# A change to a kernel

A Trainium2 kernel in raw Bass. Each change is traced through the code before it is run; then its result is given, and at the end why.

## The inputs

From the reference program:

~~~python
kernel_name = 'mk_gnn_ffn_d4_gnn_r16_c83fb4'
~~~

The reference program's inputs, by name, type and shape:

~~~text
x: float32 [3125, 256]
src: int32 [50000]
dst: int32 [50000]
edge_attr_256: float32 [50000, 256]
L0_gnn_W: float32 [256, 256]
L0_gnn_b: float32 [256]
L0_ffn_Wr: float32 [256, 8]
L0_ffn_W1s: float32 [256, 1024]
L0_ffn_b1s: float32 [1024]
L0_ffn_W2s: float32 [1024, 256]
L0_ffn_b2s: float32 [256]
L0_ffn_W1p: float32 [8, 256, 1024]
L0_ffn_b1p: float32 [8, 1024]
L0_ffn_W2p: float32 [8, 1024, 256]
L0_ffn_b2p: float32 [8, 256]
L1_gnn_W1: float32 [256, 512]
L1_gnn_b1: float32 [512]
L1_gnn_bn_gamma: float32 [512]
L1_gnn_bn_beta: float32 [512]
L1_gnn_W2: float32 [512, 256]
L1_gnn_b2: float32 [256]
L1_gnn_ln_w: float32 [256]
L1_gnn_ln_b: float32 [256]
L1_gnn_gn_w: float32 [256]
L1_gnn_gn_b: float32 [256]
L1_gnn_gn_ms: float32 [256]
L1_ffn_router_w: float32 [32, 256]
L1_ffn_router_b: float32 [32]
L1_ffn_W1: float32 [32, 256, 64]
L1_ffn_b1: float32 [32, 64]
L1_ffn_W2: float32 [32, 64, 256]
L1_ffn_b2: float32 [32, 256]
L2_gnn_W_s: float32 [256, 256]
L2_gnn_W_t: float32 [256, 256]
L2_gnn_W_attn: float32 [1, 256]
L2_gnn_W_fc: float32 [256, 256]
L2_gnn_b_fc: float32 [256]
L2_ffn_gate_w: float32 [256, 16]
L2_ffn_gate_b: float32 [16]
L2_ffn_w1: float32 [16, 256, 512]
L2_ffn_b1: float32 [16, 512]
L2_ffn_w2: float32 [16, 512, 256]
L2_ffn_b2: float32 [16, 256]
L2_ffn_gamma: float32 [256]
L2_ffn_beta: float32 [256]
L3_gnn_W: float32 [256, 256]
L3_gnn_attn_l: float32 [4, 64]
L3_gnn_attn_r: float32 [4, 64]
L3_ffn_W_fx: float32 [256, 512]
L3_ffn_b_fx: float32 [512]
L3_ffn_W_x: float32 [256, 512]
L3_ffn_b_x: float32 [512]
L3_ffn_W_slice: float32 [64, 64]
L3_ffn_b_slice: float32 [64]
L3_ffn_W_q: float32 [64, 64]
L3_ffn_W_k: float32 [64, 64]
L3_ffn_W_v: float32 [64, 64]
L3_ffn_W_out: float32 [512, 256]
L3_ffn_b_out: float32 [256]
L3_ffn_temperature: float32 [1, 8, 1, 1]
~~~

## The kernel

This version passes the check below. Parts that the changes do not touch are left out, as marked.

~~~python
from contextlib import ExitStack
import numpy as np
import concourse.bass as bass
import concourse.mybir as mybir
F32 = mybir.dt.float32
I32 = mybir.dt.int32
U32 = mybir.dt.uint32
BF16 = mybir.dt.bfloat16
F16 = mybir.dt.float16
ALU = mybir.AluOpType
ACT = mybir.ActivationFunctionType
AXX = mybir.AxisListType.X
ENG = mybir.EngineType
N = 3125
D = 256
T = 25
PT = 125
# ... lines 18 to 27 left out
    def n(self, count):
        assert 0 < count <= self.total, (count, self.total)
        return self.sem, self.base + count * self.step
# ... lines 31 to 43 left out
    def n(self, k):
        return self.marks[k % len(self.marks)].n(k // len(self.marks) + 1)
# ... lines 46 to 55 left out
class Kit:
    def __init__(self, nc, ctx, a, out):
# ... lines 58 to 62 left out
        self.bank = [ctx.enter_context(nc.psum_tensor(f"bank{i}", [128, 512], F32)) for i in range(8)]
        self.met = self.semaphore("met")
        self.own_v = Own(self.semaphore("own_v"))
# ... lines 66 to 71 left out
        self.ident = self.cst[:, 0:128]
        self.tri = self.cst[:, 128:256]
        self.ones = self.cst[:, 256:384]
        self.iota = self.cst[:, 384:512]
# ... lines 76 to 78 left out
        self.X = sb("X", [PT, T * D])
# ... lines 80 to 95 left out
        self.mv = sb("mv", [128, T * 2])
        self.sd = sb("sd", [128, T])
        self.rs = sb("rs", [128, T])
# ... lines 99 to 125 left out
    def g(self, cols, dt=F32):
        o = self.g_at
        self.g_at += cols
        assert self.g_at <= self.g_size, self.g_at
        x = self.small[:, o:o + cols]
        return x if dt is F32 else x.bitcast(dt)
    def mark(self, total, step=1, keep=False, kind="sig"):
        spare = self.spare[kind]
        phys = spare.pop(0) if spare and not keep else [self.semaphore(kind), 0]
        m = Mark(phys[0], phys[1], total, step)
        phys[1] += total * step
        if not keep:
            self.open.append((kind, phys))
        self.every.append(m)
        return m
# ... lines 141 to 160 left out
    def xt(self, t):
        return self.X[:, t * D:(t + 1) * D]
    def values(self, etype, ap, hi):
        _, vals = self.nc.values_load_multi_w_load_instructions(
            ap, engines=(etype,), min_val=0, max_val=hi,
            skip_runtime_bounds_check_because="tile numbers are sums of comparisons, bounded by the shapes")
# ... lines 167 to 175 left out
    def __init__(self, K, etype, table, hi, length=EP):
        self.K, self.etype, self.table, self.hi, self.length = K, etype, table, hi, length
# ... lines 178 to 181 left out
def ln_tile(K, v, t, src, last=None):
    v.bn_stats(K.st[0:PT, 6 * t:6 * t + 6], src).then_inc(*K.own_v.up)
    v.wait_ge(*K.own_v.all)
    v.bn_aggr(K.mv[0:PT, 2 * t:2 * t + 2], K.st[0:PT, 6 * t:6 * t + 6]).then_inc(*(last or K.own_v).up)
class LnStats:
    def __init__(self, K, fresh=False):
        self.K = K
        self.var, self.root = (K.mark(1) if fresh else None), K.mark(1)
    def scalar(self, a):
        K = self.K
# ... lines 192 to 194 left out
        a.activation(K.sd[0:PT, :], var, ACT.Sqrt, bias=K.epsT[0:PT, 0:1]).then_inc(*self.root.up)
    def vector(self, v):
        K = self.K
        v.wait_ge(*self.root.n(1))
        v.reciprocal(K.rs[0:PT, :], K.sd[0:PT, :]).then_inc(*K.own_v.up)
        v.wait_ge(*K.own_v.all)
def ln_apply(K, v, t, o, src=None):
    return v.tensor_scalar(o, K.xt(t) if src is None else src, K.mv[0:PT, 2 * t:2 * t + 1], K.rs[0:PT, t:t + 1],
                           ALU.subtract, ALU.mult)
class Group:
    def __init__(self, K, n, C, TP, wt, al, slot, row):
        self.K, self.n, self.C, self.TP, self.wt, self.slot, self.row = K, n, C, TP, wt, slot, row
# ... lines 207 to 213 left out
    def vector(self, v, val):
        K, n, C, TP, own = self.K, self.n, self.C, self.TP, self.K.own_v
# ... lines 216 to 221 left out
        v.tensor_tensor(ohv, val.unsqueeze(1).broadcast_to([PT, n, C]), K.iota[0:PT, 0:n].unsqueeze(2).broadcast_to([PT, n, C]),
                        ALU.is_equal).then_inc(*own.up)
# ... lines 224 to 253 left out
        v.tensor_tensor(scv, scv, off[0:PT, 0:n].unsqueeze(2).broadcast_to([PT, n, C]), ALU.add).then_inc(*own.up)
# ... lines 255 to 274 left out
        if n * TP <= n * C:
            ge = sc[:, 0:n * TP].rearrange("p (k i) -> p k i", i=n)
            v.wait_ge(*own.all)
            v.tensor_tensor(ge, K.iotaT[:, 0:TP].unsqueeze(2).broadcast_to([128, TP, n]),
                            tbe[:, 0:n].unsqueeze(1).broadcast_to([128, TP, n]), ALU.is_ge).then_inc(*own.up)
# ... lines 280 to 290 left out
        K, n, b = self.K, self.n, self.K.bank[7]
# ... lines 292 to 296 left out
        self.K, self.oh, self.sc, self.x = K, oh, sc, x
# ... lines 298 to 307 left out
        own = self.K.own_v
# ... lines 309 to 338 left out
        own, b = self.K.own_v, self.K.bank[7]
# ... lines 340 to 362 left out
        own = self.K.own_v
# ... lines 364 to 377 left out
        K = self.K
# ... lines 379 to 381 left out
class Sort:
# ... lines 383 to 385 left out
        self.K = K
# ... lines 387 to 417 left out
        K, a = self.K, self.K.a
# ... lines 419 to 430 left out
        K = self.K
# ... lines 432 to 441 left out
    def vector(self, v, edges):
        K, own, r = self.K, self.K.own_v, self.rank
# ... lines 444 to 474 left out
        for c in range(EC):
            if c >= 6:
                v.wait_ge(*self.deg.n(c - 5))
            v.tensor_scalar(self.ohl[c % 6][:, 0:PT], self.iota16[:, 0:PT], r.lf[:, c:c + 1], None, ALU.is_equal).then_inc(*self.oneh.up)
# ... lines 479 to 497 left out
        for e in range(self.NP):
# ... lines 499 to 503 left out
            v.tensor_scalar(self.pl[e % 4][1], self.iota16[:, 0:128], r.pf[:, c:c + 1], self.hi[:, c:c + 1],
                            ALU.is_equal, ALU.mult).then_inc(*self.place.up)
            if e == 12:
                edges.vector(v)
            if e % 10 == 5:
                t = e // 10
                if t < T:
                    if t >= 2:
                        v.wait_ge(*self.flipped.n(t - 1))
                    ln_apply(K, v, t, self.xn[t % 2][0:PT, :]).then_inc(*self.normed.up)
# ... lines 514 to 530 left out
    def tensor(self, p):
        K = self.K
# ... lines 533 to 539 left out
        for e in range(self.NP):
# ... lines 541 to 544 left out
            if e % 10 == 7 and e // 10 < T:
# ... lines 546 to 550 left out
                p.transpose(K.bank[2 + t % 2][:, 128:128 + PT], self.xn[t % 2][0:PT, 128:256], K.ident[0:PT, 0:PT]).then_inc(*self.flipped.up)
# ... lines 552 to 559 left out
    def scalar(self, a):
        K = self.K
# ... lines 562 to 565 left out
        a.activation(self.degs[0:PT, 0:T], K.bank[6][0:PT, 0:T], ACT.Sqrt, bias=K.ones[0:PT, 0:1]).then_inc(*self.root_d.up)
        a.wait_ge(*self.ready.n(1))
        for i in range(T + 1):
# ... lines 569 to 573 left out
            if i >= 1:
                t = i - 1
                a.wait_ge(*self.product.n(t + 1))
                a.activation(self.acc[0:PT, t * D:(t + 1) * D], K.bank[4 + t % 2][0:PT, 0:D], ACT.Copy, scale=K.dis[0:PT, t:t + 1]).then_inc(*self.stored.up)
    def gpsimd(self, g):
        K = self.K
# ... lines 580 to 592 left out
        self.K, self.sort = K, sort
# ... lines 594 to 598 left out
        K = self.K
# ... lines 600 to 603 left out
        K, own, r = self.K, self.K.own_v, self.rank
# ... lines 605 to 651 left out
        self.K, self.sort = K, sort
# ... lines 653 to 655 left out
        K = self.K
# ... lines 657 to 668 left out
class EdgeRows:
# ... lines 670 to 672 left out
        self.K, self.sort = K, sort
# ... lines 674 to 684 left out
        K, own, r = self.K, self.K.own_v, self.sort.rank
# ... lines 686 to 706 left out
    def sync_last(self, s):
        s.wait_ge(*self.cleared.n(1))
        s.dma_start(self.K.eaS[128 * EC:128 * NTE, :].rearrange("(k p) d -> p k d", p=128),
                    self.zero.unsqueeze(1).broadcast_to([128, NTE - EC, D])).then_inc(*self.last.up)
    def blanks(self, g):
        K = self.K
# ... lines 713 to 720 left out
        K = self.K
# ... lines 722 to 727 left out
        K = self.K
# ... lines 729 to 741 left out
class Project:
    def __init__(self, K, n_stores, fresh=False):
        self.K = K
# ... lines 745 to 749 left out
    def normalize(self, v, t):
        if t >= 2:
            v.wait_ge(*self.flipped.n(t - 1))
        ln_apply(self.K, v, t, self.xn[t % 2][0:PT, :]).then_inc(*self.normed.up)
    def transpose(self, p, t):
        K = self.K
        p.wait_ge(*self.normed.n(t + 1))
        if t >= 2:
            p.wait_ge(*self.turned.n(t - 1))
        p.transpose(K.bank[t % 2][:, 0:PT], self.xn[t % 2][0:PT, 0:128], K.ident[0:PT, 0:PT])
        p.transpose(K.bank[t % 2][:, 128:128 + PT], self.xn[t % 2][0:PT, 128:256], K.ident[0:PT, 0:PT]).then_inc(*self.flipped.up)
# ... lines 761 to 775 left out
class EdgeSum:
    RG, RO, LAG = 8, 4, 3
    def __init__(self, K, acc, edge_rows=None, beside=None):
        self.K, self.acc, self.edge_rows, self.beside = K, acc, edge_rows, beside
# ... lines 780 to 788 left out
        K = self.K
# ... lines 790 to 801 left out
    def vector(self, v):
        K, acc = self.K, self.acc
        at = Offsets(K, ENG.DVE, K.wiD, 24 * 256)
        for i in range(1, NTE + self.LAG):
            if i <= NTE:
# ... lines 807 to 809 left out
                v.tensor_scalar(self.oh[k % self.RO][:, 0:PT], K.iota[:, 0:PT], K.locD[:, k:k + 1], None, ALU.is_equal).then_inc(*self.oneh.up)
# ... lines 811 to 843 left out
class L0Out:
    def __init__(self, K, acc, t_b):
        self.K, self.acc, self.t_b = K, acc, t_b
    def vector(self, v):
        K, own = self.K, self.K.own_v
        v.wait_ge(*self.t_b)
        for t in range(T):
# ... lines 851 to 853 left out
            v.scalar_tensor_tensor(out=K.xt(t), in0=at, scalar=0.0, in1=K.xt(t), op0=ALU.max, op1=ALU.add).then_inc(*own.up)
            v.wait_ge(*own.all)
            ln_tile(K, v, t, K.xt(t))
class Moe:
    def __init__(self, K, layer, E, top, F, NT, key, router, rbias, ecols, shared=False, post=None, side=None):
        self.K, self.layer, self.E, self.top, self.F, self.NT, self.ecols, self.shared = K, layer, E, top, F, NT, ecols, shared
        self.key, self.router, self.rbias, self.post, self.side = key, router, rbias, post, side
        g = K.g
        self.hc, self.nch, self.w2off, self.C = min(128, F), (F + 127) // 128, 2 * F, T * top
        C = self.C
        K.w_at, K.g_at = 0, 0
        self.w2 = self.nch * D
        self.RW, self.LH, self.LS, self.RT = (6, 2, 4, 3) if self.nch == 1 else (3, 1, 3, 3)
        self.w2s = K.W(E * self.w2)
# ... lines 868 to 871 left out
        self.n_w = (E + self.step - 1) // self.step
        self.every = max(1, (T - 1) // self.n_w)
        self.rw, self.rb, self.b1, self.b2 = g(2 * E), g(E), g(E * self.nch), g(D)
        self.t_rw, self.t_rb, self.t_b1, self.t_b2 = K.ticket(), K.ticket(), K.ticket(), K.ticket()
        if shared:
            self.b1s = g(8)
            self.t_ws, self.t_b1s, self.t_wb = K.ticket(), K.ticket(), K.ticket()
        self.weights = K.dma(self.n_w, keep=True)
        self.ch, self.wA, self.wB = g(C), g(T), g(T)
        self.wt = g(64)
# ... lines 882 to 887 stand in the diff
        self.xT = [g(256) for _ in range(2)]
        self.lg = g(T * E)
        self.HALF = 13
        if shared:
            self.hsh = [g(8 * 128) for _ in range(2)]
            self.ysh = g(D)
# ... lines 894 to 899 left out
        K.g_at = kept[1]
        self.group = Group(K, E, C, 64, self.wt, g, self.si[0:PT, :], self.ri[0:PT, :])
# ... lines 902 to 905 left out
        if top == 2:
            self.gap, self.ratio = K.mark(1), K.mark(1)
        K.close()
        K.g_at = kept[1]
# ... lines 910 to 919 left out
        self.e_flip, self.e_turn, self.e_bias = K.mark(NT), K.mark(NT), K.mark(NT)
        self.e_hid, self.e_act = ([K.mark(NT) for _ in range(self.nh)] for _ in range(2))
        self.e_y, self.e_yc = K.mark(NT), K.mark(NT)
        self.y_out = K.ring(self.RY2, NT)
        K.close()
# ... lines 925 to 937 stand in the diff
        if layer == 2:
# ... lines 939 to 944 stand in the diff
        load(s, self.t_rw, self.rw, a[self.router])
        load(s, self.t_rb, self.rb[0:PT, :], a[self.rbias])
        if self.shared:
            load(s, self.t_ws, self.ws, a["L0_ws"])
            load(s, self.t_b1s, self.b1s, a["L0_b1s"])
            load(s, self.t_wb, K.wb[:, :], a["L0_b2s"])
        load(s, self.t_b1, self.b1[0:self.hc, :], a[self.key + "b1"])
        load(s, self.t_b2, self.b2[0:E, :], a[self.key + "b2"])
        for t in range(T):
            s.wait_ge(*self.normed.n(t + 1))
            i = t // self.every
            if t % self.every == min(1, self.every - 1) and i < self.n_w:
                lo, hi = i * self.step, min((i + 1) * self.step, E)
# ... lines 958 to 965 left out
    def scores_vector(self, v):
        K, E = self.K, self.E
# ... lines 968 to 970 left out
        for i in range(T + 3):
            if i < T:
# ... lines 973 to 975 left out
                ln_apply(K, v, i, self.xn[i % 4][0:PT, :]).then_inc(*self.normed.up)
            if i >= 3 and self.shared:
# ... lines 978 to 982 left out
                v.tensor_tensor(K.xt(t), K.xt(t), self.ysh[0:PT, :], ALU.add).then_inc(*K.own_v.up)
# ... lines 984 to 986 left out
    def choose(self, v, lo, hi):
        K, E, own = self.K, self.E, self.K.own_v
        n = hi - lo
        lg = self.lg[0:PT, lo * E:hi * E].rearrange("p (t e) -> p t e", e=E)
# ... lines 991 to 993 left out
        v.tensor_tensor(lg, K.bank[6 + (lo > 0)][0:PT, 0:n * E].rearrange("p (t e) -> p t e", e=E),
                        self.rb[0:PT, :].unsqueeze(1).broadcast_to([PT, n, E]), ALU.add).then_inc(*own.up)
        v.wait_ge(*own.all)
        for t in range(lo, hi):
            v.max(out=self.m8[0:PT, 8 * t:8 * t + 8], in_=self.lg[0:PT, t * E:(t + 1) * E]).then_inc(*own.up)
        v.wait_ge(*own.all)
        for t in range(lo, hi):
            v.max_index(out=self.i8[0:PT, 8 * t:8 * t + 8], in_max=self.m8[0:PT, 8 * t:8 * t + 8],
                        in_values=self.lg[0:PT, t * E:(t + 1) * E]).then_inc(*own.up)
        v.wait_ge(*own.all)
    def scores_flip(self, p, t):
        K = self.K
# ... lines 1006 to 1008 left out
        p.transpose(K.bank[t % 2][:, 0:PT], self.xn[t % 4][0:PT, 0:128], K.ident[0:PT, 0:PT])
        p.transpose(K.bank[t % 2][:, 128:128 + PT], self.xn[t % 4][0:PT, 128:256], K.ident[0:PT, 0:PT]).then_inc(*self.flipped.up)
    def scores_tensor(self, p):
        K, E, F = self.K, self.E, self.F
# ... lines 1013 to 1016 left out
        for t in range(T + 1):
            if t < T:
# ... lines 1019 to 1030 left out
                at = t % self.HALF * E
# ... lines 1032 to 1047 left out
        K = self.K
# ... lines 1049 to 1065 left out
    def scores_gelu(self, a, t, hf):
# ... lines 1067 to 1069 left out
        for j in range(4):
            f = 4 * hf + j
            ins = a.activation(self.hsh[t % 2][:, f * 128:f * 128 + PT], self.K.bank[3 + hf][:, j * 128:j * 128 + PT], ACT.Gelu, bias=self.b1s[:, f:f + 1])
        ins.then_inc(*self.gelu[hf].up)
    def group_vector(self, v):
        K, own, top, E = self.K, self.K.own_v, self.top, self.E
        m83 = self.m8[0:PT, :].rearrange("p (t c) -> p t c", c=8)
        i83 = self.i8[0:PT, :].rearrange("p (t c) -> p t c", c=8)
        wA, wB, tmpf = self.wA[0:PT, :], self.wB[0:PT, :], self.tmpf
        v.tensor_copy(self.ch[0:PT, :].rearrange("p (t k) -> p t k", k=top), i83[:, :, 0:top]).then_inc(*own.up)
        if top == 2:
            v.tensor_tensor(wA, m83[:, :, 1], m83[:, :, 0], ALU.subtract).then_inc(*self.gap.up)
        v.tensor_copy(self.iota16, K.iota).then_inc(*own.up)
        v.memset(self.si, 0).then_inc(*own.up)
        if top == 2:
            v.wait_ge(*self.ratio.n(1))
            v.tensor_scalar(wA, wB, 1.0, None, ALU.add).then_inc(*own.up)
            v.wait_ge(*own.all)
            v.reciprocal(wA, wA).then_inc(*own.up)
            v.wait_ge(*own.all)
            v.tensor_tensor(wB, wB, wA, ALU.mult).then_inc(*own.up)
        self.group.vector(v, self.ch[0:PT, :])
        pf, kf = self.group.pf, self.group.kf
        for c in range(self.C):
# ... lines 1094 to 1096 left out
            v.tensor_scalar(self.ohp[c % 4][0:PT, :], self.iota16[0:PT, :], pf[0:PT, c:c + 1], None, ALU.is_equal)
            v.tensor_scalar(ohk[0:PT, 0:64], self.iota16[0:PT, 0:64], kf[0:PT, c:c + 1], float(c // top), ALU.is_equal, ALU.mult)
            v.tensor_scalar(ohk[0:PT, 64:128], self.iota16[0:PT, 0:64], kf[0:PT, c:c + 1], K.tokf[:, 0:1],
                            ALU.is_equal, ALU.mult).then_inc(*self.placed.up)
# ... lines 1101 to 1115 left out
    def group_scalar(self, a):
        if self.top == 2:
            a.wait_ge(*self.gap.n(1))
            a.activation(self.wB[0:PT, :], self.wA[0:PT, :], ACT.Exp).then_inc(*self.ratio.up)
# ... lines 1120 to 1126 left out
        K = self.K
# ... lines 1128 to 1137 left out
    def expert_vector(self, v):
        K, NT, nh, hc, nch = self.K, self.NT, self.nh, self.hc, self.nch
        at = Offsets(K, ENG.DVE, self.wi2, (self.E - 1) * nch, 64)
        v.wait_ge(*self.t_b1)
        for i in range(NT + self.LS):
            if i < NT:
                off = at.at(i)
# ... lines 1145 to 1156 stand in the diff
        K, NT, nh, nch, hc, F = self.K, self.NT, self.nh, self.nch, self.hc, self.F
        at = Offsets(K, ENG.PE, self.wiB, (self.E - 1) * self.w2, 64)
        p.wait_ge(*self.weights.all)
        for i in range(NT + self.LS):
            if i < NT:
                p.wait_ge(*self.rows_in.n(i))
                if i >= 2:
                    p.wait_ge(*self.e_turn.n(i - 1))
                p.transpose(K.bank[i % 2][:, 0:128], self.xg[i % self.RX][:, 0:128], K.ident)
                p.transpose(K.bank[i % 2][:, 128:256], self.xg[i % self.RX][:, 128:256], K.ident).then_inc(*self.e_flip.up)
# ... lines 1167 to 1195 left out
    def expert_scalar(self, a):
        K, NT, nh, hc = self.K, self.NT, self.nh, self.hc
        at = Offsets(K, ENG.Activation, self.wi1, (self.E - 1) * self.ecols, 64)
        for k in range(self.RW):
            self.expert_weights(a, at, k)
        for i in range(NT + self.LS + 1):
# ... lines 1202 to 1206 left out
            if self.LH <= i < NT + self.LH:
# ... lines 1208 to 1211 left out
                for hf in range(nh):
                    a.wait_ge(*self.e_hid[hf].n(k + 1))
                    for j in range(self.nb):
                        f = 4 * hf + j
                        ins = a.activation(self.hT[k % self.RT][0:hc, f * 128:(f + 1) * 128], self.hidden(k, hf)[0:hc, j * 128:j * 128 + 128],
                                           ACT.Gelu if self.layer == 0 else ACT.Relu, bias=self.bsel[k % self.RB][0:hc, f:f + 1])
# ... lines 1218 to 1220 left out
            if i > self.LS:
                k = i - self.LS - 1
                a.wait_ge(*self.e_yc.n(k + 1))
                a.dma_start(K.ytabs[self.layer][k * 128:(k + 1) * 128, :], self.ysb[k % self.RY2]).then_inc(*self.y_out.up(k))
        for k in range(NT - self.RY2, NT):
            a.wait_ge(*self.y_out.n(k))
    def combine_gpsimd(self, g):
        K = self.K
        for c in range(self.C):
            if c >= self.RY:
# ... lines 1231 to 1239 stand in the diff
                bias = K.bank[2 + t % 2][0:PT, 0:D]
                v.wait_ge(*self.c_bias.n(t + 1))
                v.wait_ge(*self.y_in.n(top * t))
                if top == 2:
                    v.scalar_tensor_tensor(out=tp, in0=self.yr[(2 * t) % self.RY][0:PT, :], scalar=self.wA[0:PT, t:t + 1], in1=bias,
                                           op0=ALU.mult, op1=ALU.add).then_inc(*self.c_row.up)
                    v.wait_ge(*self.c_row.n(2 * t + 1))
                    v.wait_ge(*self.y_in.n(2 * t + 1))
                    v.scalar_tensor_tensor(out=tp, in0=self.yr[(2 * t + 1) % self.RY][0:PT, :], scalar=self.wB[0:PT, t:t + 1], in1=tp,
                                           op0=ALU.mult, op1=ALU.add).then_inc(*self.c_row.up)
                else:
                    v.tensor_tensor(tp, self.yr[t % self.RY][0:PT, :], bias, ALU.add).then_inc(*self.c_row.up)
                v.wait_ge(*self.c_row.n(top * (t + 1)))
# ... lines 1253 to 1298 stand in the diff
        for t in range(5 * q, 5 * q + 5):
            v.bn_stats(K.st[0:PT, 6 * t:6 * t + 6], K.xt(t)).then_inc(*own.up)
        v.wait_ge(*own.all)
        for t in range(5 * q, 5 * q + 5):
            v.bn_aggr(K.mv[0:PT, 2 * t:2 * t + 2], K.st[0:PT, 6 * t:6 * t + 6]).then_inc(*own.up)
    def table_sync(self, s):
        K = self.K
        for t in range(T):
            s.wait_ge(*self.c_norm.n(t + 1))
            s.dma_start(K.tabA[t * PT:(t + 1) * PT, :], self.table[0:PT, t * D:(t + 1) * D]).then_inc(*self.c_out.up(t))
# ... lines 1309 to 1311 left out
    def combine_tensor(self, p):
        K, E = self.K, self.E
        p.wait_ge(*self.t_b2)
        for i in range(T + 1):
            if i >= 1:
                t = i - 1
                p.wait_ge(*self.c_turn.n(t + 1))
                if t >= 2:
# ... lines 1320 to 1329 stand in the diff
            a.wait_ge(*self.c_flip.n(t + 1))
# ... lines 1331 to 1340 stand in the diff
        a.wait_ge(*self.c_var.n(q + 1))
        a.activation(K.sd[0:PT, 5 * q:5 * q + 5], var, ACT.Sqrt, bias=K.epsT[0:PT, 0:1]).then_inc(*self.c_root.up)
    def sync(self, s):
        self.scores_sync(s)
        self.K.meet(s, "s")
        if self.side:
# ... lines 1347 to 1350 left out
        if self.layer == 0:
            self.table_sync(s)
        if self.layer == 2:
            load(s, self.t_g, self.gam, self.K.a["L2f_gam"])
            load(s, self.t_be, self.bet, self.K.a["L2f_bet"])
        self.K.meet(s, "s")
    def gpsimd(self, g):
# ... lines 1358 to 1365 left out
        if self.layer == 0:
# ... lines 1367 to 1395 left out
def post_add(K, v, moe, t, tp):
    v.tensor_tensor(K.xt(t), K.xt(t), tp, ALU.add).then_inc(*K.own_v.up)
    v.wait_ge(*K.own_v.all)
    ln_tile(K, v, t, K.xt(t), moe.c_var if t % 5 == 4 else None)
def post_relu(K, v, moe, t, tp):
    v.scalar_tensor_tensor(out=K.xt(t), in0=tp, scalar=0.0, in1=K.xt(t), op0=ALU.max, op1=ALU.add).then_inc(*K.own_v.up)
    v.wait_ge(*K.own_v.all)
# ... lines 1403 to 1410 stand in the diff
class SideWork:
    def __init__(self, edges, edge_count, source, source_count):
        self.edges, self.edge_count, self.source, self.source_count = edges, edge_count, source, source_count
    def gpsimd(self, g, i):
        if self.edges:
# ... lines 1416 to 1422 left out
        K.w_at = K.g_at = 0
        self.acc, self.h1, self.h2 = K.W(T * D), K.W(4 * N), K.W(2 * N)
class L1Mlp:
    CHUNKS = [(i * 500, min(500, N - i * 500)) for i in range(7)]
    def __init__(self, K, tab, source):
        self.K, self.tab, self.source = K, tab, source
        g = K.g
        K.g_at = 0
# ... lines 1431 to 1445 left out
        self.back, self.out = K.mark(T), K.mark(T)
# ... lines 1447 to 1451 left out
    def gpsimd(self, g):
# ... lines 1453 to 1459 left out
        for t in range(T):
            g.wait_ge(*self.back.n(t + 1))
            self.source.gpsimd(g, 1)
    def tensor(self, p):
        K, acc = self.K, self.tab.acc
        p.wait_ge(*self.t_w1)
        for t in range(T):
            if t >= 2:
                p.wait_ge(*self.turned.n(t - 1))
            p.transpose(K.bank[t % 2][:, 0:PT], acc[0:PT, t * D:t * D + 128], K.ident[0:PT, 0:PT])
            p.transpose(K.bank[t % 2][:, 128:128 + PT], acc[0:PT, t * D + 128:t * D + 256], K.ident[0:PT, 0:PT]).then_inc(*self.flipped.up)
# ... lines 1471 to 1493 left out
        for t in range(T):
            if t >= 2:
                p.wait_ge(*self.out.n(t - 1))
            for o in range(2):
                m = p.transpose(K.bank[t % 2][0:PT, o * 128:(o + 1) * 128], self.h2v[:, o, t * PT:(t + 1) * PT], K.ident)
            m.then_inc(*self.back.up)
    def scalar(self, a):
        K = self.K
# ... lines 1502 to 1513 left out
        a.activation(self.b4[:, 0:4], bv[:, :, 1], ACT.Sqrt, bias=K.epsT[:, 0:1]).then_inc(*self.root1.up)
# ... lines 1515 to 1519 left out
        for i, o in enumerate((self.q[6][:, 1:2], self.q[0])):
            a.wait_ge(*self.var2.n(i + 1))
            a.activation(o, o, ACT.Sqrt, bias=K.epsT[:, 0:1]).then_inc(*self.root2.up)
# ... lines 1523 to 1526 left out
    def vector(self, v):
        K, own = self.K, self.K.own_v
# ... lines 1529 to 1593 left out
        for t in range(T):
            tp = self.tmp[t % 2][0:PT, :]
            ln_apply(K, v, t, tp).then_inc(*own.up)
            v.wait_ge(*own.all)
            v.tensor_tensor(K.xt(t), K.xt(t), tp, ALU.add).then_inc(*own.up)
            v.wait_ge(*own.all)
            v.wait_ge(*self.back.n(t + 1))
            v.tensor_tensor(K.xt(t), K.xt(t), K.bank[t % 2][0:PT, 0:D], ALU.add).then_inc(*self.out.up)
# ... lines 1602 to 1617 left out
        K.w_at = K.g_at = 0
# ... lines 1619 to 1643 left out
        K, a = self.K, self.K.a
# ... lines 1645 to 1656 left out
        K, own = self.K, self.K.own_v
# ... lines 1658 to 1732 left out
class LocRows:
    NB, P = 4, 104
    def __init__(self, K, al, pieces):
        self.K, self.pieces, self.n = K, pieces, len(pieces)
# ... lines 1737 to 1739 left out
        K = self.K
# ... lines 1741 to 1745 left out
        K, w = self.K, 128 * self.n
# ... lines 1747 to 1749 left out
    def sync(self, s):
        rows = self.row[0:self.P, :].rearrange("p (b c e) -> p b c e", b=self.NB, c=self.n)
        s.wait_ge(*self.turned.all)
        for c, (loc, table) in enumerate(self.pieces):
            s.dma_start(table.rearrange("(b p) e -> p b e", p=self.P), rows[:, :, c, :]).then_inc(*self.kept.up)
        s.wait_ge(*self.kept.all)
class Flipped:
    G = 8
    def __init__(self, K, table, al):
        self.K, self.table = K, table
# ... lines 1760 to 1763 left out
    def sync(self, s, g):
# ... lines 1765 to 1767 left out
        s.dma_start(self.row[g % 2], row.unsqueeze(0).broadcast_to([128, self.G * 128])).then_inc(*self.row_in.up(g))
    def vector(self, v, g):
        v.wait_ge(*self.row_in.n(g))
        v.tensor_scalar(self.ohT[g % 2], self.row[g % 2], self.K.lane[:, 0:1], None, ALU.is_equal).then_inc(*self.made.up)
# ... lines 1772 to 1775 left out
class L2Max:
    LF = 4
    def __init__(self, K, proj):
        self.K, self.pr = K, proj
        g = K.g
        K.w_at, K.g_at = proj.w_end, 0
# ... lines 1782 to 1794 left out
        K, ps = self.K, self.pr.ps
# ... lines 1796 to 1805 left out
        K = self.K
# ... lines 1807 to 1810 left out
    def vector(self, v):
        K, pr, LF, flip = self.K, self.pr, self.LF, self.flip
        flip.vector(v, 0)
        flip.vector(v, 1)
        for k in range(NTE + LF):
            if k < NTE:
# ... lines 1817 to 1819 left out
                v.tensor_scalar(self.no[k % 5], K.iota, K.locS[:, k:k + 1], 1.0, ALU.is_equal, ALU.subtract).then_inc(*self.hole.up)
# ... lines 1821 to 1825 left out
            if k >= LF:
                j = k - LF
                v.wait_ge(*self.field.n(j + 1))
                v.tensor_reduce(pr.TM[0:PT, j:j + 1], K.bank[4 + j % 4][0:PT, 0:128], AXX, ALU.max).then_inc(*self.top.up)
# ... lines 1830 to 1832 left out
            if k >= LF:
                j = k - LF
                v.wait_ge(*self.top.n(j + 1))
# ... lines 1836 to 1838 left out
    def scalar(self, a):
        K, pr, LF = self.K, self.pr, self.LF
        self.locs.scalar(a)
        for k in range(NTE + LF):
            if k < NTE:
# ... lines 1844 to 1846 left out
                a.activation(self.dg[k % 5], K.ident, ACT.Copy, scale=pr.Ecol[:, k:k + 1]).then_inc(*self.spread.up)
# ... lines 1848 to 1855 left out
        K, pr, LF, flip = self.K, self.pr, self.LF, self.flip
# ... lines 1857 to 1876 left out
class L2Combine:
    def __init__(self, K, proj):
        self.K, self.pr = K, proj
        g = K.g
        K.w_at, K.g_at = proj.w_end, 0
# ... lines 1882 to 1885 left out
        self.scale, self.shift = g(32), g(32)
# ... lines 1887 to 1893 left out
    def vector(self, v):
        K, pr, own = self.K, self.pr, self.K.own_v
        for i in range(T + 4):
# ... lines 1897 to 1910 left out
            if 4 <= i:
                t = i - 4
                v.wait_ge(*own.all)
                v.tensor_tensor(self.scale[0:PT, t:t + 1], pr.rden[0:PT, t:t + 1], K.rs[0:PT, t:t + 1], ALU.mult).then_inc(*own.up)
# ... lines 1915 to 1930 left out
    def scalar(self, a):
        K, pr = self.K, self.pr
        for i in range(T + 4):
            if i < T:
# ... lines 1935 to 1937 left out
                a.activation(self.ex[i % 3][0:PT, 0:NTE], self.pen[i % 4][0:PT, 0:NTE], ACT.Exp, bias=pr.nMw[0:PT, i:i + 1]).then_inc(*self.expo.up)
            if 4 <= i:
# ... lines 1940 to 1946 left out
                a.activation(row[:, 0:D], K.xt(t), ACT.Identity, scale=self.scale[0:PT, t:t + 1], bias=self.shift[0:PT, t:t + 1]).then_inc(*self.filled.up)
# ... lines 1948 to 1953 left out
class L2Sum:
    RB, LS, RO = 12, 4, 5
    def __init__(self, K, proj):
        self.K, self.pr = K, proj
        g = K.g
        K.w_at, K.g_at = proj.w_end, 0
# ... lines 1960 to 1973 left out
        K = self.K
# ... lines 1975 to 1978 left out
    def vector(self, v):
        K, pr, LS, flip = self.K, self.pr, self.LS, self.flip
# ... lines 1981 to 1983 left out
        for k in range(NTE + LS):
            if k < NTE:
                if k >= self.RO:
                    v.wait_ge(*self.weighted.n(k - self.RO + 1))
                v.tensor_scalar(self.oh[k % self.RO][:, 0:PT], K.iota[:, 0:PT], K.locD[:, k:k + 1], None, ALU.is_equal).then_inc(*self.oneh.up)
# ... lines 1989 to 2010 left out
    def scalar(self, a):
        K = self.K
        for k in range(NTE):
            s = self.sc[k % 4]
            a.wait_ge(*self.score.n(k + 1))
            a.activation(s[:, 2:3], s[:, 1:2], ACT.Exp, bias=self.gb[k % self.RB][:, DP + D:DP + D + 1]).then_inc(*self.expo.up)
# ... lines 2017 to 2020 left out
            a.activation(self.oh2[k % self.RO][:, 0:PT], self.oh[k % self.RO][:, 0:PT], ACT.Copy, scale=s[:, 2:3]).then_inc(*self.weighted.up)
    def tensor(self, p):
        K, pr, LS, flip = self.K, self.pr, self.LS, self.flip
# ... lines 2024 to 2038 left out
class L2Out:
    def __init__(self, K, proj):
        self.K, self.pr = K, proj
        K.w_at, K.g_at = proj.w_end, 0
# ... lines 2043 to 2050 left out
    def vector(self, v):
        K, own = self.K, self.K.own_v
        v.wait_ge(*self.t_b)
        for t in range(T):
            v.tensor_tensor(K.xt(t), K.xt(t), K.wb[0:PT, :], ALU.add).then_inc(*own.up)
            v.wait_ge(*own.all)
            v.wait_ge(*self.product.n(t + 1))
            v.tensor_tensor(K.xt(t), K.xt(t), K.bank[2 + t % 2][0:PT, 0:D], ALU.add).then_inc(*self.out.up)
# ... lines 2059 to 2061 left out
    def tensor(self, p):
        K, acc = self.K, self.pr.acc
        p.wait_ge(*self.t_f)
        for t in range(T):
# ... lines 2066 to 2068 left out
            p.transpose(K.bank[t % 2][:, 128:128 + PT], acc[0:PT, t * D + 128:t * D + 256], K.ident[0:PT, 0:PT]).then_inc(*self.flipped.up)
# ... lines 2070 to 2083 left out
class L3Project(Project):
    def __init__(self, K):
        W, g = K.W, K.g
        K.w_at = K.g_at = 0
# ... lines 2088 to 2105 left out
        K, a = self.K, self.K.a
# ... lines 2107 to 2114 left out
    def vector(self, v):
        K, own = self.K, self.K.own_v
# ... lines 2117 to 2119 left out
        for w, scale in ((self.wi8, 24.0), (self.wiA, float(AW)), (self.wi4, 4.0)):
            v.wait_ge(*own.all)
            v.tensor_scalar(self.tf, K.wtD[:, :], scale, None, ALU.mult).then_inc(*own.up)
# ... lines 2123 to 2133 left out
        K = self.K
# ... lines 2135 to 2144 left out
        K = self.K
# ... lines 2146 to 2162 left out
class L3Max:
    RG = 8
    def __init__(self, K, proj):
        self.K, self.pr = K, proj
        g = K.g
        K.w_at, K.g_at = proj.w_end, 0
# ... lines 2169 to 2172 left out
        self.oneh, self.spread, self.field, self.top, self.kept = (K.mark(NTE) for _ in range(5))
    def gpsimd(self, g):
        K = self.K
# ... lines 2176 to 2181 left out
        K = self.K
# ... lines 2183 to 2187 left out
    def vector(self, v):
        K, pr = self.K, self.pr
        at = Offsets(K, ENG.DVE, pr.wi4, 24 * 4)
        for i in range(3, NTE + 7):
            if i < NTE + 3:
# ... lines 2193 to 2196 left out
                v.tensor_scalar(self.no[k % 4][:, 0:PT], K.iota[:, 0:PT], K.locD[:, k:k + 1], 1.0, ALU.is_equal, ALU.subtract).then_inc(*self.oneh.up)
            if 6 <= i < NTE + 6:
# ... lines 2199 to 2202 left out
                v.tensor_reduce(self.tm[k % 4][0:PT, 0:4], K.bank[k % 4][0:PT, :].rearrange("p (h e) -> p h e", h=4), AXX, ALU.max).then_inc(*self.top.up)
            if i >= 7:
                k = i - 7
                best = pr.M3[0:PT, bass.ds(at.at(k), 4)]
                v.wait_ge(*self.top.n(k + 1))
# ... lines 2208 to 2211 left out
        K, pr = self.K, self.pr
# ... lines 2213 to 2221 left out
        K, pr = self.K, self.pr
# ... lines 2223 to 2232 left out
        self.K, self.pr = K, proj
        K.w_at, K.g_at = proj.w_end, 0
        self.t1 = K.g(T * 4)
    def vector(self, v):
        pr, own = self.pr, self.K.own_v
# ... lines 2238 to 2254 left out
        self.K, self.pr = K, proj
        g = K.g
        K.w_at, K.g_at = proj.w_end, 0
# ... lines 2258 to 2267 left out
        K = self.K
# ... lines 2269 to 2279 left out
        K, pr, own, GB = self.K, self.pr, self.K.own_v, self.GB
# ... lines 2281 to 2320 left out
        K, pr, GB = self.K, self.pr, self.GB
# ... lines 2322 to 2339 left out
        K, pr, GB = self.K, self.pr, self.GB
# ... lines 2341 to 2365 left out
        self.K, self.pr = K, proj
        K.w_at, K.g_at = proj.w_end, 0
# ... lines 2368 to 2371 left out
        K, own = self.K, self.K.own_v
# ... lines 2373 to 2402 left out
        self.K = K
        W, g = K.W, K.g
        K.w_at = K.g_at = 0
# ... lines 2406 to 2421 left out
        K.w_at, K.g_at = keep, 0
# ... lines 2423 to 2428 left out
        self.back, self.back_c = K.mark(8), K.mark(8)
        K.close()
        K.g_at = 0
# ... lines 2432 to 2435 left out
        K, a = self.K, self.K.a
# ... lines 2437 to 2452 left out
        K = self.K
# ... lines 2454 to 2540 left out
        K = self.K
# ... lines 2542 to 2563 left out
        K, own = self.K, self.K.own_v
# ... lines 2565 to 2667 left out
def build(nc, a, out):
    ctx = ExitStack()
    with ctx:
        K = Kit(nc, ctx, a, out)
# ... lines 2672 to 2674 left out
        K.w_at, K.g_at = sort.at, 0
# ... lines 2676 to 2699 left out
        m2 = Moe(K, 2, 16, 2, 512, 64, "L2f_", "L2f_wr", "L2f_br", 2048, post=post_norm)
# ... lines 2701 to 2950 left out
~~~

## The check

Each version is built for the chip and then run in the instruction-level simulator with its race detector on. The run must end, and the outputs must be finite and agree with the reference within bounds. A version can fail by a data race, a semaphore race, a deadlock, NaN or inf, wrong values, a read of memory that it has not written, or a refusal by the build. The simulator fills memory that was never written with NaN and refuses most reads of bytes that still belong to an earlier tile.

## Change 1, to the kernel above

~~~diff
--- before.py
+++ after.py
@@ -882,6 +882,7 @@
         self.wi1, self.wi2, self.wiB, self.tix = g(64, I32), g(64, I32), g(64, I32), g(64, I32)
         self.si, self.ri = g(C, I32), g(C, I32)
         self.m8, self.i8 = g(T * 8), g(T * 8, U32)
+        self.mk, self.mk2 = g(T * E), g(max(E, 8))
         kept = K.w_at, K.g_at
         self.stats = LnStats(K)
         self.xn = [g(D) for _ in range(4)]
@@ -925,13 +926,13 @@
         K.w_at, K.g_at = (0 if top == 2 else kept[0]), kept[1]
         self.RY = 4 * top
         self.yr = [g(D) for _ in range(self.RY)]
-        self.mk, self.mk2 = [g(max(E, 8)) for _ in range(2)], [g(max(E, 8)) for _ in range(2)]
         self.mkT, self.tmp = [g(128) for _ in range(2)], [g(D) for _ in range(2)]
         self.y_in = K.ring(8, C, "gather")
-        self.c_mask, self.c_flip, self.c_turn, self.c_bias = (K.mark(T) for _ in range(4))
+        self.c_flip, self.c_turn, self.c_bias = (K.mark(T) for _ in range(3))
+        self.shift = g(T)
         self.c_row = K.mark(C)
         if self.layer in (0, 2):
-            self.c_var, self.c_root = K.mark(T // 5), K.mark(T // 5)
+            self.c_var, self.c_root, self.c_shift = (K.mark(T // 5) for _ in range(3))
         if layer == 0:
             self.table = K.W(T * D)
             self.c_norm, self.c_out = K.mark(T), K.ring(4, T)
@@ -939,6 +940,7 @@
             self.ycol = K.W(T * D)
             self.gam, self.bet = K.W(D), K.W(D)
             self.t_g, self.t_be = K.ticket(), K.ticket()
+            self.c_first, self.c_base, self.c_moved, self.c_norm = K.mark(1), K.mark(T), K.mark(T // 5), K.mark(T)
         K.close()
     def scores_sync(self, s):
         K, a, E = self.K, self.K.a, self.E
@@ -1145,12 +1147,27 @@
                 if i >= self.RB:
                     v.wait_ge(*self.e_act[nh - 1].n(i - self.RB + 1))
                 v.tensor_copy(self.bsel[i % self.RB][0:hc, 0:nch], self.b1[0:hc, bass.ds(off, nch)]).then_inc(*self.e_bias.up)
+            if 2 <= i < T + 2:
+                self.mask(v, i - 2)
             if i >= self.LS:
                 k = i - self.LS
                 if k >= self.RY2:
                     v.wait_ge(*self.y_out.n(k - self.RY2))
                 v.wait_ge(*self.e_y.n(k + 1))
                 v.tensor_copy(self.ysb[k % self.RY2], K.bank[6 + k % 2][:, 0:D]).then_inc(*self.e_yc.up)
+    def mask(self, v, t):
+        K, own, E = self.K, self.K.own_v, self.E
+        m, m2 = self.mk[0:PT, t * E:(t + 1) * E], self.mk2[0:PT, 0:E]
+        if self.top == 2:
+            v.tensor_scalar(m, K.iota[0:PT, 0:E], self.ch[0:PT, 2 * t:2 * t + 1], self.wA[0:PT, t:t + 1], ALU.is_equal, ALU.mult)
+            if t:
+                v.wait_ge(*own.all)
+            v.tensor_scalar(m2, K.iota[0:PT, 0:E], self.ch[0:PT, 2 * t + 1:2 * t + 2], self.wB[0:PT, t:t + 1],
+                            ALU.is_equal, ALU.mult).then_inc(*own.up)
+            v.wait_ge(*own.all)
+            v.tensor_tensor(m, m, m2, ALU.add).then_inc(*own.up)
+        else:
+            v.tensor_scalar(m, K.iota[0:PT, 0:E], self.ch[0:PT, t:t + 1], None, ALU.is_equal)
     def hidden(self, k, hf):
         return self.K.bank[2 + self.nh * (k % self.HB) + hf]
     def expert_tensor(self, p):
@@ -1231,9 +1248,23 @@
                 g.wait_ge(*self.c_row.n(c - self.RY + 1))
             g.indirect_dma_start(out=self.yr[c % self.RY], out_offset=None, in_=K.ytabs[self.layer],
                                  in_offset=row_index(self.si, c)).then_inc(*self.y_in.up(c))
+            if self.layer == 2 and c >= 10 and c % 10 == 9:
+                self.moved_rows(g, c // 10 - 1)
+        if self.layer == 2:
+            self.moved_rows(g, T // 5 - 1)
+    def moved_rows(self, g, q):
+        K = self.K
+        x5 = K.X[:, 5 * q * D:(5 * q + 5) * D].rearrange("p (t d) -> p t d", d=D)
+        if q == 0:
+            g.wait_ge(*self.t_be)
+        g.wait_ge(*self.c_base.n(5 * q + 5))
+        g.tensor_tensor(x5, x5, self.bet[0:PT, :].unsqueeze(1).broadcast_to([PT, 5, D]), ALU.add).then_inc(*self.c_moved.up)
     def combine_vector(self, v):
-        K, own, E, top = self.K, self.K.own_v, self.E, self.top
-        for i in range(T + 2):
+        K, own, top = self.K, self.K.own_v, self.top
+        if self.layer == 2:
+            v.scalar_tensor_tensor(out=self.shift[0:PT, :], in0=K.mv[0:PT, :].rearrange("p (t c) -> p t c", c=2)[:, :, 0], scalar=-1.0,
+                                   in1=K.rs[0:PT, :], op0=ALU.mult, op1=ALU.mult).then_inc(*self.c_first.up)
+        for i in range(2, T + 2):
             if i >= 2:
                 t = i - 2
                 tp = self.tmp[t % 2][0:PT, :]
@@ -1253,46 +1284,42 @@
                 self.post(K, v, self, t, tp)
                 if self.layer in (0, 2) and t % 5 == 1 and t > 5:
                     self.five_rows(v, t // 5 - 1)
-            if i < T:
-                m, m2 = self.mk[i % 2][0:PT, 0:E], self.mk2[i % 2][0:PT, 0:E]
-                if i >= 2:
-                    v.wait_ge(*self.c_flip.n(i - 1))
-                if top == 2:
-                    v.tensor_scalar(m, K.iota[0:PT, 0:E], self.ch[0:PT, 2 * i:2 * i + 1], self.wA[0:PT, i:i + 1], ALU.is_equal, ALU.mult)
-                    v.tensor_scalar(m2, K.iota[0:PT, 0:E], self.ch[0:PT, 2 * i + 1:2 * i + 2], self.wB[0:PT, i:i + 1],
-                                    ALU.is_equal, ALU.mult).then_inc(*own.up)
-                    v.wait_ge(*own.all)
-                    v.tensor_tensor(m, m, m2, ALU.add).then_inc(*self.c_mask.up)
-                else:
-                    v.tensor_scalar(m, K.iota[0:PT, 0:E], self.ch[0:PT, i:i + 1], None, ALU.is_equal).then_inc(*self.c_mask.up)
+                if self.layer == 2 and t % 5 == 4 and t > 5:
+                    self.gained_rows(v, t // 5 - 1)
         if self.layer in (0, 2):
             self.five_rows(v, T // 5 - 1)
+        if self.layer == 2:
+            self.gained_rows(v, T // 5 - 1)
         v.wait_ge(*own.all)
     def five_rows(self, v, q):
         K, own = self.K, self.K.own_v
         v.wait_ge(*self.c_root.n(q + 1))
         v.reciprocal(K.rs[0:PT, 5 * q:5 * q + 5], K.sd[0:PT, 5 * q:5 * q + 5]).then_inc(*own.up)
         v.wait_ge(*own.all)
-        if self.layer == 0:
-            for t in range(5 * q, 5 * q + 5):
-                ln_apply(K, v, t, self.table[0:PT, t * D:(t + 1) * D]).then_inc(*self.c_norm.up)
-        if self.layer == 2:
-            self.gained_rows(v, q)
+        q5 = slice(5 * q, 5 * q + 5)
+        if self.layer == 2 and q == 0:
+            v.wait_ge(*self.c_base.all)
+        v.scalar_tensor_tensor(out=self.shift[0:PT, q5], in0=K.mv[0:PT, 10 * q:10 * q + 10].rearrange("p (t c) -> p t c", c=2)[:, :, 0], scalar=-1.0,
+                               in1=K.rs[0:PT, q5], op0=ALU.mult, op1=ALU.mult).then_inc(*self.c_shift.up)
+    def normal_rows(self, a, q):
+        K = self.K
+        a.wait_ge(*self.c_shift.n(q + 1))
+        for t in range(5 * q, 5 * q + 5):
+            if self.layer == 0:
+                o, x = self.table[0:PT, t * D:(t + 1) * D], K.xt(t)
+            else:
+                o = x = self.ycol[0:PT, t * D:(t + 1) * D]
+            a.activation(o, x, ACT.Identity, scale=K.rs[0:PT, t:t + 1], bias=self.shift[0:PT, t:t + 1]).then_inc(*self.c_norm.up)
     def gained_rows(self, v, q):
         K, own = self.K, self.K.own_v
         y = self.ycol[0:PT, 5 * q * D:(5 * q + 5) * D]
         y3 = y.rearrange("p (t d) -> p t d", d=D)
         x5 = K.X[:, 5 * q * D:(5 * q + 5) * D]
-        for t in range(5 * q, 5 * q + 5):
-            yt = self.ycol[0:PT, t * D:(t + 1) * D]
-            ln_apply(K, v, t, yt, yt).then_inc(*own.up)
         if q == 0:
             v.wait_ge(*self.t_g)
-            v.wait_ge(*self.t_be)
-        v.wait_ge(*own.all)
+        v.wait_ge(*self.c_norm.n(5 * q + 5))
         v.tensor_tensor(y3, y3, self.gam[0:PT, :].unsqueeze(1).broadcast_to([PT, 5, D]), ALU.mult).then_inc(*own.up)
-        v.wait_ge(*own.all)
-        v.tensor_tensor(y3, y3, self.bet[0:PT, :].unsqueeze(1).broadcast_to([PT, 5, D]), ALU.add).then_inc(*own.up)
+        v.wait_ge(*self.c_moved.n(q + 1))
         v.wait_ge(*own.all)
         v.tensor_tensor(x5, x5, y, ALU.add).then_inc(*own.up)
         v.wait_ge(*own.all)
@@ -1320,10 +1347,9 @@
                     p.wait_ge(*self.c_row.n(self.top * (t - 1)))
                 p.matmul(K.bank[2 + t % 2][0:PT, 0:D], self.mkT[t % 2][0:E, 0:PT], self.b2[0:E, :], start=True, stop=True).then_inc(*self.c_bias.up)
             if i < T:
-                p.wait_ge(*self.c_mask.n(i + 1))
                 if i >= 2:
                     p.wait_ge(*self.c_turn.n(i - 1))
-                p.transpose(K.bank[i % 2][0:E, 0:PT], self.mk[i % 2][0:PT, 0:E], K.ident[0:PT, 0:PT]).then_inc(*self.c_flip.up)
+                p.transpose(K.bank[i % 2][0:E, 0:PT], self.mk[0:PT, i * E:(i + 1) * E], K.ident[0:PT, 0:PT]).then_inc(*self.c_flip.up)
     def combine_scalar(self, a):
         K, E = self.K, self.E
         for t in range(T):
@@ -1331,10 +1357,15 @@
             if t >= 2:
                 a.wait_ge(*self.c_bias.n(t - 1))
             a.activation(self.mkT[t % 2][0:E, 0:PT], K.bank[t % 2][0:E, 0:PT], ACT.Copy).then_inc(*self.c_turn.up)
-            if self.layer in (0, 2) and t % 5 == 1 and t > 5:
-                self.five_roots(a, t // 5 - 1)
+            if self.layer == 2:
+                if t == 0:
+                    a.wait_ge(*self.c_first.n(1))
+                a.activation(self.ycol[0:PT, t * D:(t + 1) * D], K.xt(t), ACT.Identity, scale=K.rs[0:PT, t:t + 1],
+                             bias=self.shift[0:PT, t:t + 1]).then_inc(*self.c_base.up)
         if self.layer in (0, 2):
-            self.five_roots(a, T // 5 - 1)
+            for q in range(T // 5):
+                self.five_roots(a, q)
+                self.normal_rows(a, q)
     def five_roots(self, a, q):
         K = self.K
         var = K.mv[0:PT, 10 * q:10 * q + 10].rearrange("p (t c) -> p t c", c=2)[:, :, 1]
@@ -1403,8 +1434,7 @@
     ln_tile(K, v, t, K.xt(t))
 def post_norm(K, v, moe, t, tp):
     o = moe.ycol[0:PT, t * D:(t + 1) * D]
-    ln_apply(K, v, t, o).then_inc(*K.own_v.up)
-    v.wait_ge(*K.own_v.all)
+    v.wait_ge(*moe.c_base.n(t + 1))
     v.tensor_tensor(o, o, tp, ALU.add).then_inc(*K.own_v.up)
     v.wait_ge(*K.own_v.all)
     ln_tile(K, v, t, o, moe.c_var if t % 5 == 4 else None)
~~~

### Trace

**Step 1. The hunks in order.**
- Hunk 1 (882): `self.mk` becomes one buffer of T*E = 25*E columns and `self.mk2` one of max(E, 8), both taken before `kept`.
- Hunk 2 (925): the rotating masks and `c_mask` go; `self.shift = g(T)` and `c_shift` (T//5 = 5) arrive.
- Hunk 3 (939): layer 2 gains `c_first` (1), `c_base` (25), `c_moved` (5) and `c_norm` (25).
- Hunk 4 (1145): `expert_vector` calls `self.mask(v, i - 2)` for i in 2..26; new method `mask`.
- Hunk 5 (1231): GpSimd gains `moved_rows`, adding `bet` to five rows of X; `combine_vector` starts with the `shift` computation in layer 2 and loops i over 2..26.
- Hunk 6 (1253): mask code leaves the combine loop, `gained_rows` is called separately, `five_rows` computes `shift`, new `normal_rows` on ScalarE.
- Hunk 7 (1320): PE drops the wait on `c_mask` and transposes `mk[:, i*E:(i+1)*E]`.
- Hunk 8 (1331): ScalarE writes `ycol` for layer 2 inside its loop; `five_roots` moves out of that loop to after it.
- Hunk 9 (1403): `post_norm` waits on `c_base.n(t + 1)` instead of normalizing.

**Step 2. Mask storage.** Do other phases overwrite `mk`? It is allocated before `kept = K.w_at, K.g_at`, and the later phases restart at `kept[1]`, above it. For layer 2, E = 16, so 400 + 16 columns are added. `g_size` stands in omitted lines, so the total cannot be formed.

**Step 3. Mask order on VectorE.** For t = 0 with top 2: the first `tensor_scalar` writes m[0:E], the second writes m2 and increments own, then `v.wait_ge(*own.all)`, then the add reads both. The first write carries no increment, but VectorE's queue is strict FIFO and the second instruction's completion is waited for. For t = 1 the write of m2 comes after `if t: v.wait_ge(*own.all)`, which covers the add of t = 0 reading m2. For t = 24 (i = 26) the loop still runs, since NT + LS is at least 68 in layer 2. `ch`, `wA` and `wB` sit below `kept` and were written in the grouping phase.

**Step 4. PE reads of mk without `c_mask`.** Who orders the masks of the expert phase before the transposes? The phases are separated by `K.meet`, as `sync` shows; the bodies of the other engines' meets are left out. Nothing printed contradicts that order.

**Step 5. `shift` in layer 2.** `K.mv[0:PT, :]` viewed as 25 pairs, column 0, is [125, 25]; `K.rs[0:PT, :]` is [125, 25]; the output is [125, 25]. All start at partition 0 in SBUF, which suits VectorE. The ScalarE waits `c_first.n(1)` at t = 0 before using `shift`. Later `bn_aggr` overwrites mv[0:2] only after `post_norm` has waited `c_base.n(1)`, which follows `c_first`. That overwrite is ordered.

**Step 6. Moved roots: who meets whom?** The block removed from `combine_scalar` was `if ... t % 5 == 1 and t > 5: self.five_roots(a, t // 5 - 1)`. The roots now follow the whole loop:
`for q in range(T // 5): self.five_roots(a, q); self.normal_rows(a, q)`.
The vector side keeps its call as a context line: `if self.layer in (0, 2) and t % 5 == 1 and t > 5: self.five_rows(v, t // 5 - 1)`. Inside it is `v.wait_ge(*self.c_root.n(q + 1))`. Can ScalarE finish its 25 trips while VectorE stands at t = 6?

**Step 7. The three loops by hand, top = 2.**
- VectorE finishes rows t = 0..6. `c_row` then stands at 2*(6+1) = 14. After `self.post`, t = 6 meets the condition (6 % 5 = 1, 6 > 5), so `five_rows(v, 0)` waits for `c_root` = 1.
- PE, trip i = 9: t = 8, waits `c_turn.n(9)` and `c_row.n(2*7)` = 14, met; the matmul raises `c_bias` to 9. The transpose for i = 9 raises `c_flip` to 10.
- PE, trip i = 10: t = 9, waits `c_turn.n(10)`, then `c_row.n(2*8)` = 16. The count is 14 and VectorE is parked. PE stops here, before transpose 10.
- ScalarE: t = 9 waits `c_flip.n(10)`, met, and `c_bias.n(8)`, met; `c_turn` reaches 10. t = 10 waits `c_flip.n(11)`. Only PE's trip i = 10 raises it, and that is behind the blocked matmul.
- `five_roots(a, 0)` comes after t = 24, so `c_root` stays at 0.

The cycle is VectorE on `c_root`, ScalarE on `c_flip`, PE on `c_row`.

**Step 8. Does another line break the cycle?** Is `c_root` raised elsewhere? The printed increment is the Sqrt in `five_roots`, called only in the tail. Could `c_row` run ahead? It is incremented only by the combine rows on VectorE. With top = 1 the numbers are `c_row` = 7 after t = 6 and a needed `c_row.n(1*8)` = 8, so the same stop would occur if such a layer were in the tuple `(0, 2)` and called `five_rows`. Layer 0 is in the tuple `(0, 2)` on both sides, so it stops first, before layer 2 is reached. The order of instructions on each queue is fixed, so no schedule avoids it.

**Step 9. The remaining places.** `moved_rows(g, 0)` after gather c = 19 waits `c_base.n(5)`, which needs ScalarE t = 4, reached early; then it writes X rows 0..4 whose base reads are done. `gained_rows` waits `c_moved` before adding to X. GpSimd touches only SBUF there, which is allowed. `normal_rows` waits `c_shift`, and in layer 2 rewrites `ycol` in place after the statistics were read through `c_var` and `c_root`. The rewrite of `rs[0:5]` in `five_rows` follows `c_root`, itself behind all base reads on ScalarE's FIFO. No earlier fault appears.

**Step 10. Weighing.** The overwrite hazards close; the space total is unknown but its growth is modest. The cycle of step 7 is certain on every schedule and is met in layer 0's combine. The forecast is a deadlock, with VectorE in `five_rows(v, 0)` at t = 6, PE before the bias matmul of t = 9 and ScalarE at t = 10.

Verdict before the run: it deadlocks (chance of passing: 2 in 100).

### Result

The version deadlocked.

~~~text
DeadlockException: Deadlock detected!
simulate(): machine quiescent with 13 timeline(s) still parked — deadlock:
  Core 0: PE is stuck at I-72902 (Matmult, kernel.py:1348): sig_45 (Sem144) is 16 and must be >= 18. ACT I-49775 (Activation, kernel.py:1548) would add 1, but comes 632 instructions after I-48652, where ACT is stuck; 675 more instructions would add to it.
  Core 0: SP is stuck at I-133023 (DMACopy, kernel.py:1335): sig_22 (Sem121) is 3 and must be >= 4. ACT I-48699 (Activation, kernel.py:1312) would add 1, but comes 32 instructions after I-48652, where ACT is stuck; 259 more instructions would add to it.
  Core 0: DVE is stuck at I-9562 (Reciprocal, kernel.py:1297): sig_19 (Sem118) is 466 and must be >= 467. ACT I-48697 (Activation, kernel.py:1373) would add 1, but comes 31 instructions after I-48652, where ACT is stuck; 317 more instructions would add to it.
  Core 0: PL is stuck at I-121724 (RegisterMove, just before kernel.py:1249): sig_45 (Sem144) is 16 and must be >= 17. ACT I-49775 (Activation, kernel.py:1548) would add 1, but comes 632 instructions after I-48652, where ACT is stuck; 675 more instructions would add to it.
  Core 0: ACT is stuck at I-48652 (EventSemaphore, just 
~~~

## Trying a fix

Step 7 found this cycle: DVE at the Reciprocal needs 467 (`c_root`) and PE at the Matmult needs 18 with 16, likely its `c_row` 16 and 14 plus a base of 2; ACT, its line cut, stops before the roots. Interleaved roots are needed; `five_rows` must also lose its unreachable `c_base.all`.

~~~diff
--- before.py
+++ after.py
@@ -1298,6 +1298,6 @@
         v.wait_ge(*own.all)
         q5 = slice(5 * q, 5 * q + 5)
-        if self.layer == 2 and q == 0:
-            v.wait_ge(*self.c_base.all)
+        if self.layer == 2:
+            v.wait_ge(*self.c_base.n(5 * q + 5))
         v.scalar_tensor_tensor(out=self.shift[0:PT, q5], in0=K.mv[0:PT, 10 * q:10 * q + 10].rearrange("p (t c) -> p t c", c=2)[:, :, 0], scalar=-1.0,
                                in1=K.rs[0:PT, q5], op0=ALU.mult, op1=ALU.mult).then_inc(*self.c_shift.up)
@@ -1363,8 +1363,10 @@
                 a.activation(self.ycol[0:PT, t * D:(t + 1) * D], K.xt(t), ACT.Identity, scale=K.rs[0:PT, t:t + 1],
                              bias=self.shift[0:PT, t:t + 1]).then_inc(*self.c_base.up)
+            if self.layer in (0, 2) and t % 5 == 1 and t > 5:
+                self.five_roots(a, t // 5 - 1)
+                self.normal_rows(a, t // 5 - 1)
         if self.layer in (0, 2):
-            for q in range(T // 5):
-                self.five_roots(a, q)
-                self.normal_rows(a, q)
+            self.five_roots(a, T // 5 - 1)
+            self.normal_rows(a, T // 5 - 1)
     def five_roots(self, a, q):
         K = self.K
~~~

At t = 6 ScalarE has already raised `c_turn` and, in layer 2, `c_base` to 7, so VectorE can finish row 6 and exchange `c_root` and `c_shift`; later groups repeat this. `c_base.n(5 * q + 5)` covers exactly the `shift` columns rewritten. `gained_rows(v, 0)` runs at t = 9, after `c_norm` can reach 5. No space is added. Layer 2 has not run, so a hidden race or a value error remains the risk. Chance of passing: 86 in 100.

The patched version passed the check.

The run confirms that the roots and `normal_rows` inside ScalarE's loop end the deadlock in the check; the patched version was not run on a chip. It cures the cycle but gives up the separate tail for four of the five groups: ScalarE now waits for `c_shift` at t = 6, 11, 16 and 21 before its next mask copy. The wait `c_base.n(5 * q + 5)` adds no order, since `post_norm` has already waited for `c_base.n(5 * q + 7)` in groups 0 to 3 and for `c_base.n(25)` in the last. Neither hunk was tested alone.

## Why change 1 failed

The rule comes from the code: each queue runs in order, and a cycle is closed when a wait's only increment stands behind an instruction that needs the waiter. Per the Trainium skill, ScalarE and VectorE are strict FIFO and matmuls keep program order, so a chip would hang too.

Before the change ScalarE issued the Sqrt of group 0 right after its `c_turn` increment of t = 6. That Sqrt needed only `c_var` from row 4, so VectorE met its root wait at row 6.

The trace in hindsight. Step 7 decided it; its counts and the stops of PE at t = 9 and ScalarE at t = 10 recount correctly. Step 8's claim that layer 0 stops first is confirmed by the parked SP: on that queue only `table_sync` waits on `c_norm`.

Step 3 is false in "NT + LS is at least 68 in layer 2": F = 512 gives nch = 4 and LS = 3, so the sum is 67; trip 26 still runs.

Step 9 passed over `self.c_base.all`: in layer 2 VectorE at t = 6 would need 25 base rows while PE needs `c_row` 16. It also passed over the `c_norm` wait in `gained_rows`, which in layer 2 VectorE meets at t = 9 while `normal_rows` stood in ScalarE's tail. The patched version mends both places; the failing run stopped before it reached either.

Steps 2 and 4 rested on left-out lines, the space total and the other engines' meets. The patched version, which keeps both, settles them for the check.

To carry over. When work that raises a semaphore is moved out of a loop to after it, find every wait on that semaphore still inside the partner engine's loop and count how far the rotating buffers let the first engine run while the partner stands there.
